# A change to a kernel

A Trainium2 kernel in raw Bass. Each change is traced through the code before it is run; then its result is given, and at the end why.

## The inputs

From the reference program:

~~~python
kernel_name = 'mk_macaron_d1_jaxref_r8_9af003'
~~~

The reference program's inputs, by name, type and shape:

~~~text
L0_attn_x: float32 [4, 1024, 128]
L0_attn_Wq: float32 [128, 128]
L0_attn_Wk: float32 [128, 64]
L0_attn_Wv: float32 [128, 64]
L0_attn_memory: float32 [64, 64]
L0_attn_memory_norm: float32 [64]
L0_attn_memory_weight: float32 [1]
L0_ffn_w_gate: int32 [384, 128]
L0_ffn_w_up: int32 [384, 128]
L0_ffn_w_down: int32 [128, 384]
~~~

## The kernel

This version passes the check below.

~~~python
from contextlib import ExitStack
import concourse.bass as bass
from concourse import mybir
P = 128
B, S, D = 4, 1024, 128
HEADS_KV, GROUP, DH = 8, 2, 8
KV = HEADS_KV * DH
HID = 384
KH = HID // P
CH = 512
TPC = CH // P
CHUNKS = B * S // CH
TILES = S // P
PAIRS = B * HEADS_KV
PARTS = 3
QROWS = PARTS * PARTS * DH
MAXROW = 96
SLOTS = 4
LEAD = 3
WARM_UP = 14
LN_EPS = 1e-5
FFN_SCALE = 1.0 / 127.0
TANH_SCALE = 0.5 * FFN_SCALE
Y_SCALE = 0.5 * 0.5 * FFN_SCALE ** 3
SM_SCALE = float(DH) ** -0.5
VW = DH + 1
VPAD = 32
MCOLS = GROUP * PARTS * TILES
def build(nc, x, wq, wk, wv, memory, memory_norm, memory_weight, wg_t, wu_t, wd_t, out):
    f32, bf16, i32 = mybir.dt.float32, mybir.dt.bfloat16, mybir.dt.int32
    ALU, ACT, AX = mybir.AluOpType, mybir.ActivationFunctionType, mybir.AxisListType
    q_spill = nc.dram_tensor("q_spill", [PAIRS * GROUP * DH, PARTS, S], bf16, kind="Internal").ap()
    k_spill = nc.dram_tensor("k_spill", [PAIRS * DH, PARTS, S], bf16, kind="Internal").ap()
    x_rows = x.rearrange("b (t p) d -> p (b t) d", p=P)
    out_rows = out.rearrange("b (t p) d -> p (b t) d", p=P)
    ctx = ExitStack()
    with ctx:
        def sb(name, shape, dt=f32):
            return ctx.enter_context(nc.sbuf_tensor(name, shape, dt))
        def bank(name):
            return ctx.enter_context(nc.psum_tensor(name, [P, 512], f32))
        def sem(name):
            return ctx.enter_context(nc.semaphore(name))
        ident = sb("ident", [P, P])
        ident_b = sb("ident_b", [P, P], bf16)
        wq_s, wk_s, wv_s = sb("wq_s", [P, D]), sb("wk_s", [P, KV]), sb("wv_s", [P, KV])
        mem_s = sb("mem_s", [P, D])
        norm_s = sb("norm_s", [P, GROUP])
        w_int = sb("w_int", [P, 3, HID], i32)
        w_f = sb("w_f", [P, 3, HID])
        mw = sb("mw", [P, 1])
        mix = sb("mix", [P, 6])
        w_col, omw_col = mix[:, 4:5], mix[:, 5:6]
        x_n = sb("x_n", [P, 2, TPC, D])
        x_r = sb("x_r", [P, 2, TPC, D])
        st6 = sb("st6", [P, 2, TPC, 6])
        mv = sb("mv", [P, 2, TPC, 2])
        rstd = sb("rstd", [P, 2, 4, TPC])
        neg_half, neg_one = sb("neg_half", [P, TPC]), sb("neg_one", [P, TPC])
        x_hat = sb("x_hat", [P, 2, TPC, D])
        x_t = sb("x_t", [P, 2, CH])
        th = sb("th", [P, 2, CH])
        gated = sb("gated", [P, 2, CH])
        hid = sb("hid", [P, 2, KH, CH])
        out_c = sb("out_c", [P, 2, TPC, D])
        x1_c = sb("x1_c", [P, 2, TPC, D])
        st6b = sb("st6b", [P, TPC, 6])
        mvb = sb("mvb", [P, TPC, 2])
        rstdb = sb("rstdb", [P, 4, TPC])
        xn_hat = sb("xn_hat", [P, TPC, D])
        xn_t = sb("xn_t", [P, CH])
        q_p = sb("q_p", [P, 2, PARTS, CH], bf16)
        k_p = sb("k_p", [KV, 2, PARTS, CH], bf16)
        q_r, k_r = sb("q_r", [P, CH]), sb("k_r", [KV, CH])
        q_neg, q_exp, q_elu = sb("q_neg", [P, CH]), sb("q_exp", [P, CH]), sb("q_elu", [P, CH])
        r_den = sb("r_den", [P, 2, TPC * GROUP])
        a_mem = sb("a_mem", [P, TPC, D])
        v_all = sb("v_all", [P, PAIRS, TILES * VW])
        xm = sb("xm", [P, PAIRS, TILES, GROUP * DH])
        q_op = sb("q_op", [P, SLOTS, GROUP, S], bf16)
        k_op = sb("k_op", [P, SLOTS, S], bf16)
        mx = sb("mx", [P, 2, GROUP, TILES, 2])
        m16 = sb("m16", [P, 2, GROUP, TILES])
        m_neg, m_res = sb("m_neg", [P, GROUP, TILES]), sb("m_res", [P, GROUP, TILES])
        m_parts = sb("m_parts", [P, 2, PARTS, GROUP, TILES], bf16)
        m_rows = sb("m_rows", [MCOLS, 2, P], bf16)
        probs = sb("probs", [P, 2, 2 * GROUP, 512])
        v9 = sb("v9", [P, 2, TILES, VPAD])
        o_t = sb("o_t", [P, 2, 512])
        o_s = sb("o_s", [P, 2, 4, 4, VW])
        r_sum = sb("r_sum", [P, 2, 4, 4])
        r_mix = sb("r_mix", [P, 4, 4])
        omw_16 = sb("omw_16", [P, 4, 4])
        o_n = sb("o_n", [P, 4, 4, DH])
        banks = [bank(f"bank{n}") for n in range(8)]
        gate_b, up_b = (banks[0], banks[2]), (banks[1], banks[3])
        tr_b, y_b, q_b, k_b = banks[4], banks[5], banks[6], banks[7]
        a_b, t_b, pv_b, misc_b = banks[0:3], banks[3:6], banks[6], banks[7]
        xn_in, xr_in = [sem("xn_in0"), sem("xn_in1")], [sem("xr_in0"), sem("xr_in1")]
        w_loaded = sem("w_loaded")
        mem_loaded, mw_loaded = sem("mem_loaded"), sem("mw_loaded")
        zeroed, ones_set, ident_set, op_set = sem("zeroed"), sem("ones_set"), sem("ident_set"), sem("op_set")
        w_cast, mw_exp, mix_step = sem("w_cast"), sem("mw_exp"), sem("mix_step")
        class FfnSems:
            def __init__(self, tag):
                self.src, self.ln, self.root, self.xhat = (sem(f"{tag}_{n}") for n in ("src", "ln", "root", "xhat"))
                self.scale = sem(f"{tag}_scale")
                self.xt_ps, self.xt, self.gu, self.th = (sem(f"{tag}_{n}") for n in ("xt_ps", "xt", "gu", "th"))
                self.gated, self.hidden, self.y, self.res = (
                    sem(f"{tag}_{n}") for n in ("gated", "hidden", "y", "res"))
        f1, f3 = FfnSems("ffn1"), FfnSems("ffn2")
        ln2, root2, scale2 = sem("ln2"), sem("root2"), sem("scale2")
        xn_ready, xn_ps, xn_sb = sem("xn_ready"), sem("xn_ps"), sem("xn_sb")
        q_ps, k_ps, v_ps, v_sb = sem("q_ps"), sem("k_ps"), sem("v_ps"), sem("v_sb")
        q1_done, q_res, q2_done, q3_done = sem("q1_done"), sem("q_res"), sem("q2_done"), sem("q3_done")
        k1_done, k_res, k2_done, k3_done = sem("k1_done"), sem("k_res"), sem("k2_done"), sem("k3_done")
        q_min, q_expd, q_elud, am_ps = sem("q_min"), sem("q_expd"), sem("q_elud"), sem("am_ps")
        am_step, am_done, xm_done = sem("am_step"), sem("am_done"), sem("xm_done")
        spilled = [sem("spilled0"), sem("spilled1")]
        loaded = [sem(f"loaded{s}") for s in range(SLOTS)]
        a_ready, a_used, m_max, m_split, m_ps, m_sb, m_in = (
            sem(n) for n in ("a_ready", "a_used", "m_max", "m_split", "m_ps", "m_sb", "m_in"))
        t_ready, p_ready, pv_done, pv_sb = (sem(n) for n in ("t_ready", "p_ready", "pv_done", "pv_sb"))
        v9_ready, o_ps, o_sb, o_rec, o_norm, xm_added = (
            sem(n) for n in ("v9_ready", "o_ps", "o_sb", "o_rec", "o_norm", "xm_added"))
        stored = [sem("stored0"), sem("stored1")]
        waits_passed = sem("waits_passed")
        CREDIT = 16
        LOADS = GROUP + PARTS
        block = ctx.enter_context(nc.Block())
        def at(n, c, k):
            return c * n + k
        def chunk(pair, h, k):
            d, h = divmod(h + k, 2)
            there = not isinstance(pair, int) or 0 <= 2 * (pair + d) + h < CHUNKS
            return (pair + d, h) if there else None
        def do(step, pair, h, k, *more):
            c = chunk(pair, h, k)
            if c is not None:
                step(*c, *more)
        def later(pair, h, n):
            return not isinstance(pair, int) or 2 * pair + h >= n
        def chunk_loop(eng, body):
            for pair in (-1, 0):
                body(pair, 0)
                body(pair, 1)
            with eng.Fori(1, CHUNKS // 2 - 1) as pair:
                body(pair, 0)
                body(pair, 1)
            body(CHUNKS // 2 - 1, 0)
            body(CHUNKS // 2 - 1, 1)
        def phase3_loop(eng, body):
            body(0, 0)
            body(0, 1)
            with eng.Fori(1, CHUNKS // 2 - 1) as pair:
                body(pair, 0)
                body(pair, 1)
            body(CHUNKS // 2 - 1, 0)
            body(CHUNKS // 2 - 1, 1)
        def attention_loop(eng, body, before_last=None):
            body(0, True, False)
            with eng.Fori(1, PAIRS // SLOTS - 1) as it:
                body(it, False, False)
            if before_last:
                before_last()
            body(PAIRS // SLOTS - 1, False, True)
        def wait_alone(eng, semaphore, count):
            eng.wait_ge(semaphore, count)
            if not isinstance(count, int):
                eng.sem_inc(waits_passed, 1)
        def ahead(i):
            return (1, i + LEAD) if i + LEAD < TILES else (2, i + LEAD - TILES)
        @block.sync
        def _(sp):
            def rows_of(pair, h):
                return x_rows[:, bass.ds(pair * (2 * TPC) + h * TPC, TPC), :]
            def load_n(pair, h):
                if later(pair, h, 2):
                    sp.wait_ge(f1.xhat, at(2, pair, h - 1))
                sp.dma_start(x_n[:, h, :, :], rows_of(pair, h)).then_inc(xn_in[h], 16)
            def load_r(pair, h):
                if later(pair, h, 2):
                    sp.wait_ge(f1.res, at(2, pair, h - 1))
                sp.dma_start(x_r[:, h, :, :], rows_of(pair, h)).then_inc(xr_in[h], 16)
            def load_pair(J, slot):
                R = DH * PARTS
                for g in range(GROUP):
                    v = q_spill[bass.ds(J * (GROUP * DH) + g * DH, DH), :, :]
                    sp.dma_start(q_op[0:QROWS, slot, g, :],
                                 bass.AP(v.tensor, v.offset, [[0, PARTS], [S, R], [1, S]])).then_inc(loaded[slot], 16)
                for a in range(PARTS):
                    v = k_spill[bass.ds(J * DH, DH), a, :]
                    sp.dma_start(k_op[R * a:R * a + R, slot, :],
                                 bass.AP(v.tensor, v.offset, [[PARTS * S, DH], [0, PARTS], [1, S]])
                                 ).then_inc(loaded[slot], 16)
            def spill(pair, h):
                sp.wait_ge(q3_done, at(2, pair, h + 1))
                sp.dma_start(q_spill[bass.ds(pair * P, P), :, h * CH:(h + 1) * CH],
                             q_p[:, h, :, :]).then_inc(spilled[h], 16)
                sp.wait_ge(k3_done, at(2, pair, h + 1))
                sp.dma_start(k_spill[bass.ds(pair * KV, KV), :, h * CH:(h + 1) * CH],
                             k_p[:, h, :, :]).then_inc(spilled[h], 16)
            def phase1(pair, h):
                do(load_n, pair, h, 3)
                do(load_r, pair, h, 1)
                do(spill, pair, h, -2)
            load_n(0, 0)
            load_n(0, 1)
            sp.dma_start(mw[:, :], bass.AP(memory_weight.tensor, memory_weight.offset, [[0, P], [1, 1]])
                         ).then_inc(mw_loaded, 16)
            load_r(0, 0)
            sp.dma_start(wq_s[:, :], wq).then_inc(mem_loaded, 16)
            sp.dma_start(wk_s[:, :], wk).then_inc(mem_loaded, 16)
            sp.dma_start(wv_s[:, :], wv).then_inc(mem_loaded, 16)
            sp.wait_ge(zeroed, 1)
            for g in range(GROUP):
                sp.dma_start(mem_s[KV * g:KV * g + KV, KV * g:KV * g + KV], memory).then_inc(mem_loaded, 16)
                sp.dma_start(norm_s[KV * g:KV * g + KV, g:g + 1],
                             memory_norm.rearrange("(n a) -> n a", a=1)).then_inc(mem_loaded, 16)
            load_n(1, 0)
            phase1(0, 0)
            phase1(0, 1)
            with sp.Fori(1, CHUNKS // 2 - 2) as pair:
                phase1(pair, 0)
                phase1(pair, 1)
            for c in range(CHUNKS - 4, CHUNKS):
                phase1(*divmod(c, 2))
            sp.wait_ge(op_set, 3)
            for h in range(2):
                sp.wait_ge(spilled[h], CREDIT + 32)
            for s in range(SLOTS - 1):
                load_pair(s, s)
            spill(CHUNKS // 2 - 1, 0)
            spill(CHUNKS // 2 - 1, 1)
            def m_to_operand(K, slot, par):
                sp.wait_ge(m_sb, at(1, K, 1))
                sp.dma_start(q_op[MAXROW:MAXROW + PARTS, slot, :, :].rearrange("a g (t p) -> a (g t) p", p=P),
                             m_rows[:, par, :]).then_inc(m_in, 16)
            m_to_operand(0, 0, 0)
            for h in range(2):
                sp.wait_ge(spilled[h], CREDIT + 32 * B)
            def pairs(it, first, last):
                for u in range(SLOTS):
                    J = it * SLOTS + u
                    if not (last and u > 0):
                        if not (first and u == 0):
                            sp.wait_ge(t_ready, at(32, J, 0))
                        load_pair(J + SLOTS - 1, (u + SLOTS - 1) % SLOTS)
                    if not (last and u == SLOTS - 1):
                        m_to_operand(J + 1, (u + 1) % SLOTS, (u + 1) % 2)
            attention_loop(sp, pairs)
            def store(pair, h):
                sp.wait_ge(f3.res, at(2, pair, h + 1))
                sp.dma_start(out_rows[:, bass.ds(pair * (2 * TPC) + h * TPC, TPC), :],
                             out_c[:, h, :, :]).then_inc(stored[h], 16)
            with sp.Fori(0, CHUNKS // 2) as pair:
                store(pair, 0)
                store(pair, 1)
            for h in range(2):
                sp.wait_ge(stored[h], 16 * (CHUNKS // 2))
        @block.gpsimd
        def _(pool):
            for h in range(2):
                pool.sem_inc(spilled[h], CREDIT)
            pool.memset(neg_half[:, :], -0.5)
            pool.memset(neg_one[:, :], -1.0)
            pool.memset(mem_s[:, :], 0.0)
            pool.memset(norm_s[:, :], 0.0).then_inc(zeroed, 1)
            pool.memset(ident[:, :], 0.0)
            pool.memset(ident_b[:, :], 0.0).then_inc(ident_set, 1)
            pool.wait_ge(ident_set, 1)
            for m in (ident, ident_b):
                pool.affine_select(out=m[:, :], in_=m[:, :], compare_op=ALU.not_equal, fill=1.0, base=0,
                                   pattern=[[-1, P]], channel_multiplier=1).then_inc(ident_set, 1)
            def x1_plus_memory(pair, h):
                wait_alone(pool, am_done, at(2, pair, h + 1))
                dst = xm[:, bass.ds(pair * HEADS_KV, HEADS_KV), h * TPC:(h + 1) * TPC, :]
                for m in range(TPC):
                    i = pool.tensor_tensor(
                        dst[:, :, m, :], a_mem[:, m, :].rearrange("p (j e) -> p j e", j=HEADS_KV),
                        x1_c[:, h, m, :].rearrange("p (j e) -> p j e", j=HEADS_KV), ALU.add)
                i.then_inc(xm_done, 1)
            def scale_and_bias(agg, rs, steps, n, ready):
                pool.tensor_scalar(rs[:, 0, :], agg[:, :, 1], LN_EPS, None, ALU.add)
                pool.tensor_tensor(rs[:, 2, :], agg[:, :, 0], neg_one[:, :], ALU.mult).then_inc(steps, 1)
                wait_alone(pool, steps, n + 1)
                pool.tensor_tensor(rs[:, 1, :], rs[:, 0, :], neg_half[:, :], ALU.pow).then_inc(steps, 1)
                wait_alone(pool, steps, n + 2)
                pool.tensor_tensor(rs[:, 3, :], rs[:, 2, :], rs[:, 1, :], ALU.mult).then_inc(ready, 1)
            def ffn_scale(f, pair, h):
                wait_alone(pool, f.ln, at(4, pair, 2 * h + 2))
                scale_and_bias(mv[:, h, :, :], rstd[:, h, :, :], f.root, at(4, pair, 2 * h), f.scale)
            def ffn1_scale(pair, h):
                ffn_scale(f1, pair, h)
            def proj_scale(pair, h):
                wait_alone(pool, ln2, at(4, pair, 2 * h + 2))
                scale_and_bias(mvb, rstdb, root2, at(4, pair, 2 * h), scale2)
            def phase1(pair, h):
                do(proj_scale, pair, h, -1)
                do(x1_plus_memory, pair, h, -2)
                do(ffn1_scale, pair, h, 2)
            pool.memset(v_all[:, :, :], 1.0).then_inc(ones_set, 1)
            chunk_loop(pool, phase1)
            pool.memset(v9[:, :, :, :], 0.0)
            phase1(CHUNKS // 2, 0)
            phase1(CHUNKS // 2, 1)
            def split_max(K, par):
                wait_alone(pool, m_max, at(1, K, 1))
                pool.tensor_scalar(m_neg[:, :, :], m16[:, par, :, :], -1.0, None, ALU.mult).then_inc(m_split, 1)
                wait_alone(pool, m_split, at(5, K, 1))
                pool.tensor_copy(m_parts[:, par, 0, :, :], m_neg[:, :, :]).then_inc(m_split, 1)
                wait_alone(pool, m_split, at(5, K, 2))
                pool.tensor_tensor(m_res[:, :, :], m_neg[:, :, :], m_parts[:, par, 0, :, :],
                                   ALU.subtract).then_inc(m_split, 1)
                wait_alone(pool, m_split, at(5, K, 3))
                pool.tensor_copy(m_parts[:, par, 1, :, :], m_res[:, :, :]).then_inc(m_split, 1)
                wait_alone(pool, m_split, at(5, K, 4))
                pool.tensor_tensor(m_parts[:, par, 2, :, :], m_res[:, :, :], m_parts[:, par, 1, :, :],
                                   ALU.subtract).then_inc(m_split, 1)
            def values(J, par):
                pool.tensor_copy(v9[:, par, :, 0:VW], v_all[:, J, :].rearrange("p (t e) -> p t e", t=TILES)
                                 if isinstance(J, int) else
                                 v_all[:, bass.ds(J, 1), :].rearrange("p a (t e) -> p (a t) e", t=TILES)
                                 ).then_inc(v9_ready, 1)
            def add_attention(J, par):
                wait_alone(pool, o_rec, at(1, J, 1))
                pool.tensor_tensor(r_mix[:, :, :], r_sum[:, par, :, :], omw_16[:, :, :], ALU.mult).then_inc(o_norm, 1)
                wait_alone(pool, o_norm, at(2, J, 1))
                pool.tensor_tensor(o_n[:, :, :, :], o_s[:, par, :, :, 0:DH],
                                   r_mix[:, :, :].unsqueeze(3).broadcast_to([P, 4, 4, DH]), ALU.mult
                                   ).then_inc(o_norm, 1)
                wait_alone(pool, o_norm, at(2, J, 2))
                for g in range(GROUP):
                    dst = xm[:, bass.ds(J, 1), :, DH * g:DH * g + DH].rearrange("p a (h c) d -> p (a h) c d", h=2)
                    i = pool.tensor_tensor(dst, dst, o_n[:, :, 2 * g:2 * g + 2, :].rearrange("p c h d -> p h c d"),
                                           ALU.add)
                i.then_inc(xm_added, 1)
            wait_alone(pool, v_sb, CHUNKS)
            values(0, 0)
            split_max(0, 0)
            def pairs(it, first, last):
                for u in range(SLOTS):
                    J = it * SLOTS + u
                    if not (last and u == SLOTS - 1):
                        if not (first and u == 0):
                            wait_alone(pool, pv_done, at(1, J, 0))
                        values(J + 1, (u + 1) % 2)
                    if last and u == SLOTS - 1:
                        gather_x2(1, 0)
                    if not (first and u == 0):
                        add_attention(J - 1, (u - 1) % 2)
                    if not (last and u == SLOTS - 1):
                        split_max(J + 1, (u + 1) % 2)
                    if last and u in (0, 1, 3):
                        ffn_scale(f3, *divmod((0, 1, None, 2)[u], 2))
            def before_last():
                gather_x2(0, 0)
                gather_x2(0, 1)
            def gather_x2(pair, h):
                if later(pair, h, 2):
                    wait_alone(pool, f3.xhat, at(2, pair, h - 1))
                wait_alone(pool, xm_added, at(HEADS_KV, pair, HEADS_KV))
                src = xm[:, bass.ds(pair * HEADS_KV, HEADS_KV), h * TPC:(h + 1) * TPC, :]
                for m in range(TPC):
                    i = pool.tensor_copy(x_n[:, h, m, :].rearrange("p (j e) -> p j e", j=HEADS_KV), src[:, :, m, :])
                i.then_inc(f3.src, 1)
            attention_loop(pool, pairs, before_last)
            gather_x2(1, 1)
            add_attention(PAIRS - 1, 1)
            ffn_scale(f3, 1, 1)
            with pool.Fori(2, CHUNKS // 2) as pair:
                for h in range(2):
                    gather_x2(pair, h)
                    ffn_scale(f3, pair, h)
        @block.scalar
        def _(act):
            for n, w in enumerate((wg_t, wu_t)):
                act.dma_start(w_int[:, n, :], w).then_inc(w_loaded, 16)
            act.dma_start(w_int[:, 2, :].rearrange("p (k d) -> p k d", k=KH),
                          wd_t.rearrange("(k p) d -> p k d", p=P)).then_inc(w_loaded, 16)
            def normalise(src, dst, rs, ready, tiles=range(TPC)):
                for m in tiles:
                    i = act.activation(dst[:, m, :], src[:, m, :], ACT.Identity, bias=rs[:, 3, m:m + 1],
                                       scale=rs[:, 1, m:m + 1])
                if tiles[-1] == TPC - 1:
                    i.then_inc(ready, 1)
            def ffn_normalise(f, pair, h, tiles=range(TPC)):
                act.wait_ge(f.scale, at(2, pair, h + 1))
                if later(pair, h, 2):
                    act.wait_ge(f.xt_ps, at(2, pair, h - 1))
                normalise(x_n[:, h, :, :], x_hat[:, h, :, :], rstd[:, h, :, :], f.xhat, tiles)
            def proj_normalise(pair, h):
                act.wait_ge(scale2, at(2, pair, h + 1))
                if later(pair, h, 1):
                    act.wait_ge(xn_ps, at(2, pair, h))
                normalise(x1_c[:, h, :, :], xn_hat, rstdb, xn_ready)
            def ffn_xt(f, pair, h, src=tr_b):
                act.wait_ge(f.xt_ps, at(2, pair, h + 1))
                act.activation(x_t[:, h, :], src[:, :], ACT.Copy).then_inc(f.xt, 1)
            def ffn_tanh(f, pair, h, k):
                n = KH * h + k
                act.wait_ge(f.gu, at(2 * KH, pair, n + 1))
                if later(pair, h, 1) or k == 2:
                    act.wait_ge(f.hidden, at(2 * KH, pair, n - 1))
                act.activation(th[:, n % 2, :], gate_b[n % 2][:, :], ACT.Tanh, scale=TANH_SCALE).then_inc(f.th, 1)
            def proj_xn(pair, h):
                act.wait_ge(xn_ps, at(2, pair, h + 1))
                act.activation(xn_t[:, :], tr_b[:, :], ACT.Copy).then_inc(xn_sb, 1)
            def proj_first(pair, h):
                act.wait_ge(spilled[h], at(32, pair, CREDIT))
                act.wait_ge(q_ps, at(2, pair, h + 1))
                act.activation(q_p[:, h, 0, :], q_b[:, :], ACT.Copy).then_inc(q1_done, 1)
                act.wait_ge(k_ps, at(2, pair, h + 1))
                act.activation(k_p[:, h, 0, :], k_b[0:KV, :], ACT.Copy).then_inc(k1_done, 1)
                act.wait_ge(v_ps, at(2, pair, h + 1))
                if isinstance(pair, int) and pair == 0 and h == 0:
                    act.wait_ge(ones_set, 1)
                for m in range(TPC):
                    o = (h * TPC + m) * VW
                    i = act.activation(v_all[:, bass.ds(pair * HEADS_KV, HEADS_KV), o:o + DH],
                                       tr_b[:, KV * m:KV * m + KV].rearrange("p (j d) -> p j d", d=DH), ACT.Copy)
                i.then_inc(v_sb, 1)
            def proj_second(pair, h):
                act.wait_ge(q_min, at(2, pair, h + 1))
                act.activation(q_exp[:, :], q_neg[:, :], ACT.Exp).then_inc(q_expd, 1)
                act.wait_ge(q_res, at(2, pair, h + 1))
                act.activation(q_p[:, h, 1, :], q_r[:, :], ACT.Copy).then_inc(q2_done, 1)
                act.wait_ge(k_res, at(2, pair, h + 1))
                act.activation(k_p[:, h, 1, :], k_r[:, :], ACT.Copy).then_inc(k2_done, 1)
            def phase1(pair, h):
                if isinstance(pair, int) and 2 * pair + h == 0:
                    act.wait_ge(mw_loaded, 16)
                    act.activation(mix[:, 0:1], mw[:, :], ACT.Exp, scale=-1.0)
                    act.activation(mix[:, 1:2], mw[:, :], ACT.Exp).then_inc(mw_exp, 1)
                do(lambda *c: ffn_tanh(f1, *c, 1), pair, h, 0)
                do(lambda *c: ffn_xt(f1, *c), pair, h, 1)
                do(lambda *c: ffn_tanh(f1, *c, 2), pair, h, 0)
                do(proj_normalise, pair, h, -1)
                do(lambda *c: ffn_tanh(f1, *c, 0), pair, h, 1)
                do(proj_xn, pair, h, -1)
                do(proj_first, pair, h, -1)
                do(proj_second, pair, h, -1)
                do(lambda *c: ffn_normalise(f1, *c), pair, h, 2)
            chunk_loop(act, phase1)
            phase1(CHUNKS // 2, 0)
            def max_rows(K, par):
                act.wait_ge(m_ps, at(1, K, 1))
                act.activation(m_rows[:, par, :], misc_b[:, :].bitcast(bf16)[0:MCOLS, 0:P], ACT.Copy
                               ).then_inc(m_sb, 1)
            def sums_out(J, par):
                act.wait_ge(o_ps, at(1, J, 1))
                act.activation(o_s[:, par, :, :, :],
                               misc_b[:, :].rearrange("p (c q e) -> p c q e", c=4, q=4)[:, :, :, 0:VW],
                               ACT.Copy).then_inc(o_sb, 1)
            def pv_out(J, par):
                act.wait_ge(pv_done, at(1, J, 1))
                act.activation(o_t[:, par, :], pv_b[:, :], ACT.Copy).then_inc(pv_sb, 1)
            max_rows(0, 0)
            def pairs(it, first, last):
                for u in range(SLOTS):
                    J = it * SLOTS + u
                    for i in range(TILES):
                        for q in range(2 * GROUP):
                            act.wait_ge(t_ready, at(32, J, 4 * i + q + 1))
                            act.activation(probs[:, i % 2, q, :], t_b[(4 * i + q) % 3][:, :], ACT.Exp,
                                           scale=SM_SCALE).then_inc(p_ready, 1)
                            if i == 2 and q == 1 and not (first and u == 0):
                                sums_out(J - 1, (u - 1) % 2)
                            if i == 6 and q == 1 and not (last and u == SLOTS - 1):
                                max_rows(J + 1, (u + 1) % 2)
                        if i == 0 and not (first and u == 0):
                            pv_out(J - 1, (u - 1) % 2)
                        if last and u in (1, 2) and i < TPC:
                            ffn_normalise(f3, 0, u - 1, range(i, i + 1))
                        if last and u == 2 and i == 5:
                            ffn_xt(f3, 0, 0, banks[2])
                        if last and u == 2 and i == 7:
                            ffn_tanh(f3, 0, 0, 0)
            attention_loop(act, pairs)
            pv_out(PAIRS - 1, 1)
            def phase3(pair, h):
                ffn_tanh(f3, pair, h, 1)
                if isinstance(pair, int) and 2 * pair + h == 0:
                    sums_out(PAIRS - 1, 1)
                do(lambda *c: ffn_xt(f3, *c), pair, h, 1)
                ffn_tanh(f3, pair, h, 2)
                do(lambda *c: ffn_tanh(f3, *c, 0), pair, h, 1)
                do(lambda *c: ffn_normalise(f3, *c), pair, h, 2)
            phase3_loop(act, phase3)
        @block.vector
        def _(dve):
            def moments(src, s6, agg, steps, n):
                for m in range(TPC):
                    i = dve.bn_stats(s6[:, m, :], src(m))
                i.then_inc(steps, 1)
                wait_alone(dve, steps, n + 1)
                for m in range(TPC):
                    i = dve.bn_aggr(agg[:, m, :], s6[:, m, :])
                i.then_inc(steps, 1)
            def ffn_moments(f, pair, h):
                if later(pair, h, 2):
                    dve.wait_ge(f.xhat, at(2, pair, h - 1))
                if f is f1:
                    dve.wait_ge(xn_in[h], at(16, pair, 16))
                else:
                    dve.wait_ge(f.src, at(2, pair, h + 1))
                moments(lambda m: x_n[:, h, m, :], st6[:, h, :, :], mv[:, h, :, :], f.ln, at(4, pair, 2 * h))
            def ffn_hidden(f, pair, h, k):
                n = KH * h + k
                dve.wait_ge(f.th, at(2 * KH, pair, n + 1))
                dve.scalar_tensor_tensor(gated[:, n % 2, :], th[:, n % 2, :], 1.0, gate_b[n % 2][:, :],
                                         ALU.add, ALU.mult).then_inc(f.gated, 1)
                dve.wait_ge(f.gated, at(2 * KH, pair, n + 1))
                dve.tensor_tensor(hid[:, h, k, :], gated[:, n % 2, :], up_b[n % 2][:, :],
                                  ALU.mult).then_inc(f.hidden, 1)
            def ffn_residual(f, pair, h):
                dve.wait_ge(f.y, at(2, pair, h + 1))
                if f is f1:
                    dve.wait_ge(xr_in[h], at(16, pair, 16))
                    if later(pair, h, 2):
                        dve.wait_ge(xm_done, at(2, pair, h - 1))
                    dve.scalar_tensor_tensor(x1_c[:, h, :, :].rearrange("p t d -> p (t d)"), y_b[:, :], Y_SCALE,
                                             x_r[:, h, :, :].rearrange("p t d -> p (t d)"), ALU.mult, ALU.add
                                             ).then_inc(f.res, 1)
                else:
                    if later(pair, h, 2):
                        dve.wait_ge(stored[h], at(16, pair, 0))
                    for m in range(TPC):
                        x2 = xm[:, bass.ds(pair * HEADS_KV, HEADS_KV), h * TPC + m, :]
                        i = dve.scalar_tensor_tensor(
                            out_c[:, h, m, :].rearrange("p (j e) -> p j e", j=HEADS_KV),
                            y_b[:, P * m:P * m + P].rearrange("p (j e) -> p j e", j=HEADS_KV), Y_SCALE, x2,
                            ALU.mult, ALU.add)
                    i.then_inc(f.res, 1)
            def proj_moments(pair, h):
                dve.wait_ge(f1.res, at(2, pair, h + 1))
                if later(pair, h, 1):
                    dve.wait_ge(xn_ready, at(2, pair, h))
                moments(lambda m: x1_c[:, h, m, :], st6b, mvb[:, :, :], ln2, at(4, pair, 2 * h))
            def proj_residues(pair, h):
                dve.wait_ge(q1_done, at(2, pair, h + 1))
                dve.tensor_scalar(q_neg[:, :], q_b[:, :], 0.0, None, ALU.min).then_inc(q_min, 1)
                dve.tensor_tensor(q_r[:, :], q_b[:, :], q_p[:, h, 0, :], ALU.subtract).then_inc(q_res, 1)
                dve.wait_ge(k1_done, at(2, pair, h + 1))
                dve.tensor_tensor(k_r[:, :], k_b[0:KV, :], k_p[:, h, 0, :], ALU.subtract).then_inc(k_res, 1)
            def proj_thirds(pair, h):
                dve.wait_ge(q_expd, at(2, pair, h + 1))
                dve.scalar_tensor_tensor(q_elu[:, :], q_exp[:, :], -1.0, q_b[:, :], ALU.add, ALU.max
                                         ).then_inc(q_elud, 1)
                dve.wait_ge(q2_done, at(2, pair, h + 1))
                dve.tensor_tensor(q_p[:, h, 2, :], q_r[:, :], q_p[:, h, 1, :], ALU.subtract).then_inc(q3_done, 1)
                dve.wait_ge(k2_done, at(2, pair, h + 1))
                dve.tensor_tensor(k_p[:, h, 2, :], k_r[:, :], k_p[:, h, 1, :], ALU.subtract).then_inc(k3_done, 1)
            def memory_read(pair, h):
                dve.wait_ge(am_ps, at(2, pair, h + 1))
                dve.reciprocal(r_den[:, 0, :], k_b[:, 0:TPC * GROUP]).then_inc(am_step, 1)
                dve.wait_ge(am_step, at(4, pair, 2 * h + 1))
                dve.tensor_scalar(r_den[:, 1, :], r_den[:, 0, :], w_col, None, ALU.mult).then_inc(am_step, 1)
                dve.wait_ge(am_step, at(4, pair, 2 * h + 2))
                if isinstance(pair, int) and 2 * pair + h == CHUNKS - 1:
                    dve.wait_ge(xm_done, CHUNKS - 1)
                dve.tensor_tensor(a_mem[:, :, :].rearrange("p t (g e) -> p (t g) e", g=GROUP),
                                  q_b[:, :].rearrange("p (n e) -> p n e", e=KV),
                                  r_den[:, 1, :].unsqueeze(2).broadcast_to([P, TPC * GROUP, KV]),
                                  ALU.mult).then_inc(am_done, 1)
            def mixing_weights():
                dve.wait_ge(mw_exp, 1)
                dve.tensor_scalar(mix[:, 2:4], mix[:, 0:2], 1.0, None, ALU.add).then_inc(mix_step, 1)
                dve.wait_ge(mix_step, 1)
                dve.reciprocal(mix[:, 4:6], mix[:, 2:4]).then_inc(mix_step, 1)
                dve.wait_ge(mix_step, 2)
                dve.tensor_copy(omw_16[:, :, :].rearrange("p a b -> p (a b)"), omw_col.broadcast_to([P, 16])
                                ).then_inc(mix_step, 1)
            ZROW = QROWS // 32 * 32
            dve.memset(k_op[ZROW:MAXROW, :, :], 0.0).then_inc(op_set, 1)
            ffn_moments(f1, 0, 0)
            ffn_moments(f1, 0, 1)
            dve.wait_ge(w_loaded, 16 * 3)
            dve.tensor_copy(w_f[:, :, :], w_int[:, :, :]).then_inc(w_cast, 1)
            dve.memset(q_op[ZROW:MAXROW, :, :, :], 0.0).then_inc(op_set, 1)
            dve.memset(k_op[MAXROW:MAXROW + PARTS, :, :], 1.0).then_inc(op_set, 1)
            def phase1(pair, h):
                if isinstance(pair, int) and 2 * pair + h == 0:
                    mixing_weights()
                do(proj_thirds, pair, h, -2)
                do(lambda *c: ffn_hidden(f1, *c, 1), pair, h, 0)
                do(lambda *c: ffn_hidden(f1, *c, 2), pair, h, 0)
                do(memory_read, pair, h, -2)
                if not (isinstance(pair, int) and pair < 0):
                    do(lambda *c: ffn_moments(f1, *c), pair, h, 2)
                do(lambda *c: ffn_hidden(f1, *c, 0), pair, h, 1)
                do(lambda *c: ffn_residual(f1, *c), pair, h, 0)
                do(proj_residues, pair, h, -1)
                do(proj_moments, pair, h, 0)
            def row_maxima(K, par, st, quarters=range(2 * GROUP)):
                for q in quarters:
                    n = 4 * st + q
                    dve.wait_ge(a_ready, at(32, K, n + 1))
                    dve.tensor_reduce(mx[:, par, q // 2, st, q % 2:q % 2 + 1], a_b[n % 3][:, :], AX.X, ALU.max
                                      ).then_inc(a_used, 1)
            def whole_maxima(K, par):
                dve.wait_ge(a_used, at(32, K, 32))
                dve.tensor_reduce(m16[:, par, :, :], mx[:, par, :, :, :], AX.X, ALU.max).then_inc(m_max, 1)
            def reciprocals(J, par):
                dve.wait_ge(o_sb, at(1, J, 1))
                dve.reciprocal(r_sum[:, par, :, :], o_s[:, par, :, :, DH]).then_inc(o_rec, 1)
            def first_maxima(start, end):
                for n in range(start, end):
                    row_maxima(0, 0, n // 4, [n % 4])
            chunk_loop(dve, phase1)
            before, last = (CHUNKS // 2 - 1, 0), (CHUNKS // 2 - 1, 1)
            proj_thirds(*before)
            first_maxima(0, 3)
            memory_read(*before)
            first_maxima(3, 5)
            proj_residues(*last)
            first_maxima(5, 8)
            proj_thirds(*last)
            first_maxima(8, 14)
            memory_read(*last)
            first_maxima(14, 4 * TILES)
            whole_maxima(0, 0)
            for st in range(LEAD):
                row_maxima(1, 1, st)
            def pairs(it, first, last):
                for u in range(SLOTS):
                    J = it * SLOTS + u
                    for i in range(TILES):
                        n, st = ahead(i)
                        if not (last and u + n >= SLOTS):
                            row_maxima(J + n, (u + n) % 2, st)
                            if st == TILES - 1:
                                whole_maxima(J + n, (u + n) % 2)
                        if i == 3 and not (first and u == 0):
                            reciprocals(J - 1, (u - 1) % 2)
                        if last and i == 4 and u in (0, 1, 3):
                            ffn_moments(f3, *divmod((0, 1, None, 2)[u], 2))
                        if last and u == 3 and i == 1:
                            ffn_hidden(f3, 0, 0, 0)
            attention_loop(dve, pairs)
            def phase3(pair, h):
                ffn_hidden(f3, pair, h, 1)
                if isinstance(pair, int) and 2 * pair + h == 0:
                    reciprocals(PAIRS - 1, 1)
                if not (isinstance(pair, int) and 2 * pair + h == 0):
                    do(lambda *c: ffn_moments(f3, *c), pair, h, 2)
                ffn_hidden(f3, pair, h, 2)
                do(lambda *c: ffn_hidden(f3, *c, 0), pair, h, 1)
                ffn_residual(f3, pair, h)
            phase3_loop(dve, phase3)
        @block.tensor
        def _(pe):
            mm = pe.matmul
            def ffn_transpose(f, pair, h, dst=tr_b):
                pe.wait_ge(f.xhat, at(2, pair, h + 1))
                if f is f1 and later(pair, h, 3):
                    pe.wait_ge(v_sb, at(2, pair, h - 2))
                for m in range(TPC):
                    i = pe.transpose(dst[:, P * m:P * m + P], x_hat[:, h, m, :], ident[:, :])
                i.then_inc(f.xt_ps, 1)
            def ffn_up(f, pair, h, k):
                n = KH * h + k
                if f is f1 and isinstance(pair, int) and 2 * pair + h + k == 0:
                    pe.wait_ge(w_cast, 1)
                if k == 0:
                    pe.wait_ge(f.xt, at(2, pair, h + 1))
                if later(pair, h, 1) or k == 2:
                    pe.wait_ge(f.hidden, at(2 * KH, pair, n - 1))
                mm(gate_b[n % 2][:, :], w_f[:, 0, P * k:P * k + P], x_t[:, h, :], start=True, stop=True)
                mm(up_b[n % 2][:, :], w_f[:, 1, P * k:P * k + P], x_t[:, h, :], start=True, stop=True).then_inc(f.gu, 1)
            def ffn_down(f, pair, h):
                if later(pair, h, 1):
                    pe.wait_ge(f.res, at(2, pair, h))
                for blocks in (range(KH - 1), range(KH - 1, KH)):
                    pe.wait_ge(f.hidden, at(2 * KH, pair, KH * h + blocks[-1] + 1))
                    for m in range(TPC):
                        for k in blocks:
                            i = mm(y_b[:, P * m:P * m + P], hid[:, h, k, P * m:P * m + P], w_f[:, 2, P * k:P * k + P],
                                   start=(m == 0 and k == 0), stop=(m == TPC - 1 and k == KH - 1))
                i.then_inc(f.y, 1)
            def proj_transpose(pair, h):
                pe.wait_ge(xn_ready, at(2, pair, h + 1))
                for m in range(TPC):
                    i = pe.transpose(tr_b[:, P * m:P * m + P], xn_hat[:, m, :], ident[:, :])
                i.then_inc(xn_ps, 1)
            def proj(pair, h):
                pe.wait_ge(xn_sb, at(2, pair, h + 1))
                if later(pair, h, 1):
                    pe.wait_ge(am_done, at(2, pair, h))
                mm(q_b[:, :], wq_s[:, :], xn_t[:, :], start=True, stop=True).then_inc(q_ps, 1)
                mm(k_b[0:KV, :], wk_s[:, :], xn_t[:, :], start=True, stop=True).then_inc(k_ps, 1)
                for m in range(TPC):
                    i = mm(tr_b[:, KV * m:KV * m + KV], xn_t[:, P * m:P * m + P], wv_s[:, :], start=True, stop=True)
                i.then_inc(v_ps, 1)
            def memory_product(pair, h):
                pe.wait_ge(q_elud, at(2, pair, h + 1))
                pe.wait_ge(q3_done, at(2, pair, h + 1))
                pe.wait_ge(k_res, at(2, pair, h + 1))
                for m in range(TPC):
                    mm(q_b[:, P * m:P * m + P], q_elu[:, P * m:P * m + P], mem_s[:, :], start=True, stop=True)
                    i = mm(k_b[:, GROUP * m:GROUP * (m + 1)], q_elu[:, P * m:P * m + P], norm_s[:, :],
                           start=True, stop=True)
                i.then_inc(am_ps, 1)
            pe.wait_ge(ident_set, 3)
            for _ in range(WARM_UP):
                mm(misc_b[:, 0:P], ident[:, :], ident[:, :], start=True, stop=True)
            def phase1(pair, h):
                do(lambda *c: ffn_up(f1, *c, 1), pair, h, 0)
                do(lambda *c: ffn_up(f1, *c, 2), pair, h, 0)
                do(lambda *c: ffn_transpose(f1, *c), pair, h, 1)
                if isinstance(pair, int) and pair == 0 and h == 1:
                    pe.wait_ge(mem_loaded, 16 * 7)
                do(memory_product, pair, h, -2)
                do(lambda *c: ffn_up(f1, *c, 0), pair, h, 1)
                do(proj_transpose, pair, h, -1)
                do(lambda *c: ffn_down(f1, *c), pair, h, 0)
                do(proj, pair, h, -1)
            def max_scores(it, u, J, n, st, q):
                K, slot = J + n, (u + n) % SLOTS
                idx = 4 * st + q
                if idx == 0:
                    pe.wait_ge(loaded[slot], at(LOADS * 16, it + (u + n) // SLOTS, LOADS * 16))
                if not (isinstance(K, int) and K == 0 and idx < 3):
                    pe.wait_ge(a_used, at(32, K, (-1, 0, -2)[idx] if idx < 3 else idx - 2))
                g, half = q // 2, q % 2
                mm(a_b[idx % 3][:, :], q_op[0:MAXROW, slot, g, P * st:P * st + P],
                   k_op[0:MAXROW, slot, 512 * half:512 * half + 512], start=True, stop=True).then_inc(a_ready, 1)
            def scores(J, u, i, q):
                idx = 4 * i + q
                if idx == 0:
                    pe.wait_ge(m_in, at(16, J, 16))
                if not (isinstance(J, int) and J == 0 and idx < 3):
                    pe.wait_ge(p_ready, at(32, J, (-1, 0, -2)[idx] if idx < 3 else idx - 2))
                g, half = q // 2, q % 2
                mm(t_b[idx % 3][:, :], k_op[0:MAXROW + PARTS, u, P * i:P * i + P],
                   q_op[0:MAXROW + PARTS, u, g, 512 * half:512 * half + 512], start=True, stop=True
                   ).then_inc(t_ready, 1)
            def weigh_values(J, par, i):
                pe.wait_ge(p_ready, at(32, J, 4 * i + 4))
                if i == 0:
                    pe.wait_ge(v9_ready, at(1, J, 1))
                    if not (isinstance(J, int) and J == 0):
                        pe.wait_ge(pv_sb, at(1, J, 0))
                for q in range(2 * GROUP):
                    m = mm(pv_b[VPAD * q:VPAD * q + VPAD, :], v9[:, par, i, :], probs[:, i % 2, q, :],
                           start=(i == 0), stop=(i == TILES - 1))
                if i == TILES - 1:
                    m.then_inc(pv_done, 1)
            def transpose_max(K, par):
                if not (isinstance(K, int) and K < 2):
                    pe.wait_ge(o_sb, at(1, K, -1))
                wait_alone(pe, m_split, at(5, K, 5))
                pe.transpose(misc_b[:, :].bitcast(bf16)[0:MCOLS, 0:P],
                             m_parts[:, par, :, :, :].rearrange("p a g t -> p (a g t)"), ident_b[:, :]
                             ).then_inc(m_ps, 1)
            def transpose_sums(J, par):
                pe.wait_ge(pv_sb, at(1, J, 1))
                if not (isinstance(J, int) and J == PAIRS - 1):
                    pe.wait_ge(m_sb, at(1, J, 2))
                else:
                    pe.wait_ge(o_sb, PAIRS - 1)
                for c in range(4):
                    i = pe.transpose(misc_b[:, P * c:P * c + P], o_t[:, par, P * c:P * c + P], ident[:, :])
                i.then_inc(o_ps, 1)
            chunk_loop(pe, phase1)
            pe.wait_ge(f1.hidden, KH * CHUNKS)
            before, last = (CHUNKS // 2 - 1, 0), (CHUNKS // 2 - 1, 1)
            def first_scores(start, end):
                for n in range(start, end):
                    max_scores(0, 0, 0, n // (4 * TILES), n // 4 % TILES, n % 4)
            first_scores(0, 3)
            memory_product(*before)
            proj_transpose(*last)
            first_scores(3, 5)
            proj(*last)
            first_scores(5, 11)
            memory_product(*last)
            first_scores(11, 4 * (TILES + LEAD - 1))
            pe.wait_ge(am_done, CHUNKS)
            pe.wait_ge(v_sb, CHUNKS)
            transpose_max(0, 0)
            first_scores(4 * (TILES + LEAD - 1), 4 * (TILES + LEAD))
            def pairs(it, first, last):
                for u in range(SLOTS):
                    J = it * SLOTS + u
                    for i in range(TILES):
                        n, st = ahead(i)
                        if i == 2 and not (first and u == 0):
                            transpose_sums(J - 1, (u - 1) % 2)
                        if i == 6 and not (last and u == SLOTS - 1):
                            transpose_max(J + 1, (u + 1) % 2)
                        for q in range(2 * GROUP):
                            scores(J, u, i, q)
                            if not (last and u + n >= SLOTS):
                                max_scores(it, u, J, n, st, q)
                        if i > 0:
                            weigh_values(J, u % 2, i - 1)
                        elif not (first and u == 0):
                            weigh_values(J - 1, (u - 1) % 2, TILES - 1)
                        if last and u == 2 and i == 5:
                            pe.wait_ge(a_used, 32 * PAIRS)
                            ffn_transpose(f3, 0, 0, banks[2])
                        if last and u == 2 and i == 6:
                            ffn_up(f3, 0, 0, 0)
            attention_loop(pe, pairs)
            weigh_values(PAIRS - 1, 1, TILES - 1)
            def phase3(pair, h):
                ffn_up(f3, pair, h, 1)
                if isinstance(pair, int) and 2 * pair + h == 0:
                    transpose_sums(PAIRS - 1, 1)
                do(lambda *c: ffn_transpose(f3, *c), pair, h, 1)
                ffn_up(f3, pair, h, 2)
                do(lambda *c: ffn_up(f3, *c, 0), pair, h, 1)
                ffn_down(f3, pair, h)
            phase3_loop(pe, phase3)
def kernel(L0_attn_x, L0_attn_Wq, L0_attn_Wk, L0_attn_Wv, L0_attn_memory, L0_attn_memory_norm,
           L0_attn_memory_weight, L0_ffn_w_gate, L0_ffn_w_up, L0_ffn_w_down):
    import numpy as np
    import concourse.bacc as bacc
    from concourse.bass_utils import run_bass_kernel_spmd
    arrays = {
        "x": L0_attn_x, "wq": L0_attn_Wq, "wk": L0_attn_Wk, "wv": L0_attn_Wv, "memory": L0_attn_memory,
        "memory_norm": L0_attn_memory_norm, "memory_weight": L0_attn_memory_weight,
        "wg_t": np.asarray(L0_ffn_w_gate).T, "wu_t": np.asarray(L0_ffn_w_up).T, "wd_t": np.asarray(L0_ffn_w_down).T,
    }
    arrays = {n: np.ascontiguousarray(a) for n, a in arrays.items()}
    nc = bacc.Bacc("TRN2", target_bir_lowering=False, num_devices=1)
    args = [nc.dram_tensor(n, a.shape, mybir.dt.from_np(a.dtype), kind="ExternalInput").ap()
            for n, a in arrays.items()]
    out = nc.dram_tensor("out", (B, S, D), mybir.dt.float32, kind="ExternalOutput").ap()
    build(nc, *args, out)
    run = run_bass_kernel_spmd(nc, [arrays], core_ids=[0])
    return run.results[0]["out"]
~~~

## The check

Each version is built for the chip and then run in the instruction-level simulator with its race detector on. The run must end, and the outputs must be finite and agree with the reference within bounds. A version can fail by a data race, a semaphore race, a deadlock, NaN or inf, wrong values, a read of memory that it has not written, or a refusal by the build. The simulator fills memory that was never written with NaN and refuses most reads of bytes that still belong to an earlier tile. The race detector takes semaphore waits and drains, with what follows from them, as order. Queue order serves between TensorE's matmuls and transposes, except in the row-tile case below; on another engine it does not order a compute instruction's write after an earlier compute instruction's read, whatever the distance. It also counts as data races, when nothing orders them, two engines on one PSUM bank and 32-partition quadrant, reads included; two matmuls from different row tiles of one tiling mode into one bank and quadrant; and two Pool instructions in which different Q7 cores both read or both write the same 16 partitions, the cores being counted from each operand's start partition. A wait on an engine's compute instruction covers its earlier compute instructions. Most reads of SBUF or PSUM bytes last written under another tensor's name are refused, padding included.

## Change 1, to the kernel above

~~~diff
--- before.py
+++ after.py
@@ -15,6 +15,7 @@
 PARTS = 3
 QROWS = PARTS * PARTS * DH
 MAXROW = 96
+ZROW = QROWS // 32 * 32
 SLOTS = 4
 LEAD = 3
 WARM_UP = 14
@@ -260,6 +261,11 @@
                 sp.wait_ge(stored[h], 16 * (CHUNKS // 2))
         @block.gpsimd
         def _(pool):
+            def constant_rows():
+                pool.memset(q_op[:, :, :, :], 0.0).then_inc(op_set, 1)
+                pool.wait_ge(op_set, 2)
+                pool.memset(k_op[MAXROW:P, :, :], 1.0).then_inc(op_set, 1)
+                pool.wait_ge(op_set, 3)
             for h in range(2):
                 pool.sem_inc(spilled[h], CREDIT)
             pool.memset(neg_half[:, :], -0.5)
@@ -299,6 +305,8 @@
                 do(proj_scale, pair, h, -1)
                 do(x1_plus_memory, pair, h, -2)
                 do(ffn1_scale, pair, h, 2)
+                if isinstance(pair, int) and 2 * pair + h == -1:
+                    constant_rows()
             pool.memset(v_all[:, :, :], 1.0).then_inc(ones_set, 1)
             chunk_loop(pool, phase1)
             pool.memset(v9[:, :, :, :], 0.0)
@@ -571,14 +579,11 @@
                 dve.wait_ge(mix_step, 2)
                 dve.tensor_copy(omw_16[:, :, :].rearrange("p a b -> p (a b)"), omw_col.broadcast_to([P, 16])
                                 ).then_inc(mix_step, 1)
-            ZROW = QROWS // 32 * 32
             dve.memset(k_op[ZROW:MAXROW, :, :], 0.0).then_inc(op_set, 1)
             ffn_moments(f1, 0, 0)
             ffn_moments(f1, 0, 1)
             dve.wait_ge(w_loaded, 16 * 3)
             dve.tensor_copy(w_f[:, :, :], w_int[:, :, :]).then_inc(w_cast, 1)
-            dve.memset(q_op[ZROW:MAXROW, :, :, :], 0.0).then_inc(op_set, 1)
-            dve.memset(k_op[MAXROW:MAXROW + PARTS, :, :], 1.0).then_inc(op_set, 1)
             def phase1(pair, h):
                 if isinstance(pair, int) and 2 * pair + h == 0:
                     mixing_weights()
~~~

### Trace

1. The hunks, in order.
- Constants: `ZROW = QROWS // 32 * 32` becomes a module name.
- Pool head: a helper `constant_rows()` is defined. It sets `q_op` (all partitions) to 0 and `k_op[MAXROW:P]` to 1, with two increments of `op_set` and waits for 2 and 3.
- Pool `phase1`: calls the helper when `2 * pair + h == -1`.
- Vector: drops its local `ZROW`, the memset of `q_op[ZROW:MAXROW]` and the memset of `k_op[MAXROW:MAXROW + PARTS]`, with their two increments of `op_set`.

2. `ZROW`: QROWS = 3*3*8 = 72, and 72 // 32 * 32 = 64, the old value. The remaining user, `dve.memset(k_op[ZROW:MAXROW, :, :], 0.0)`, finds the global name, and nothing in that function assigns it any more. It still writes partitions 64 to 95.

3. How often does the helper run? `chunk_loop` calls body(-1,0), body(-1,1), body(0,0), body(0,1), then the register loop for pairs 1 and 2, then pair 3. The index values are -2, -1, 0, 1. Inside `Fori` the pair is not an int, so the test fails there. Pair 3 gives 6 and 7, and the two trailing calls with pair 4 give 8 and 9. It runs exactly once, after `ffn1_scale` of chunk (0,1).

4. Can the count of `op_set` be ambiguous? There are three increments: D from the Vector memset of `k_op[64:96]`, P1 from the `q_op` memset and P2 from the `k_op[96:128]` memset. P2 is issued after `pool.wait_ge(op_set, 2)`, so only D and P1 together can satisfy that wait, in either arrival order. The value 3 needs all three, for Pool and for `sp.wait_ge(op_set, 3)` alike. Nothing clears the semaphore and nobody waits for 1. No wait here has two sets of increments that meet it.

5. Could it hang? D is Vector's first instruction and has no wait before it. Pool reaches the helper after `ffn_scale` of chunks 0 and 1, which needs `f1.ln` from `ffn_moments(f1, 0, 0)` and `(0, 1)`. Those need `xn_in`, loaded by SP before any `op_set` wait. SP's wait for 3 comes after its phase 1 loop, and Pool's path to the helper needs nothing that SP issues after it. The chain ends.

6. Pool cores: the `q_op` memset starts at partition 0, so core 6 writes partitions 96 to 111. The `k_op` memset starts at 96, so, counted from its start, core 0 takes 96 to 111 and core 1 takes 112 to 127. Is that the Q7 overlap? The Trainium skill's GPSIMD page says that consecutive Pool instructions are no barrier between cores and that a wait on the producer's completion semaphore is needed where one reads partitions that a different core wrote in the one before. `pool.wait_ge(op_set, 2)` requires P1, which is attached to the `q_op` memset and covers the earlier Pool instructions too. `pool.wait_ge(op_set, 3)` likewise separates the second memset from every later Pool instruction. Both sides are fenced.

7. Legality: both are SBUF bf16 memsets; Pool touches no PSUM. `k_op[MAXROW:P]` starts at 96 and spans 32 partitions, within 128. No allocation grows.

8. Does the wider `q_op` memset overwrite loaded data? `load_pair` writes `q_op[0:72]` and `k_op[0:72]`, and the first `load_pair` stands after `sp.wait_ge(op_set, 3)`. `m_to_operand` writes `q_op[96:99]` still later. No DMA touches either tensor before the wait, and PE reads neither before `loaded[slot]`. The order runs memset, SP wait, DMA, `loaded`, PE.

9. Are all rows that are read written? `max_scores` reads rows 0 to 95: `q_op` rows 72 to 95 come from Pool's zeros and `k_op` rows 72 to 95 from Vector's zeros. `scores` reads up to row 98: `k_op` rows 96 to 98 are ones, and `q_op` rows 96 to 98 come from `m_rows`, guarded by `m_in`. Slot 3, first loaded inside `pairs`, was covered by the same memsets. Products in rows 72 to 95 stay 0*0. Rows 99 to 127 are unread.

10. Vector and Pool write `k_op` at the same time perhaps, but on partitions 64–95 and 96–127, so the bytes are disjoint. On Vector, the removed memsets had no waits of their own; `w_f` copy is now followed by `mixing_weights`, which waits on `mw_exp` and touches other tensors. PE learns of `w_f` through `w_cast`, unchanged.

11. Weighing: no fault was found. The riskiest new access is the `k_op[MAXROW:P]` memset with its shifted core mapping, and `pool.wait_ge(op_set, 2)` before it and `pool.wait_ge(op_set, 3)` after it close it. The forecast is a pass with unchanged values.

Verdict before the run: it passes the check (chance of passing: 94 in 100).

### Result

The version passed the check.

## Why change 1 passed

A near version failed with a data race:

~~~text
RaceCondition: Serialization hazard (Pool instruction with Q7 core 4 writing SBUF partitions 64-79 then Pool instruction with Q7 core 0 writing SBUF partitions 64-79): the earlier instruction is Pool instruction #22 and engine Pool is only synchronized with Pool instructions through #21 when the current instruction issues; two Q7 cores both reading, or both writing, the same 16 SBUF partitions at the same time can corrupt data and hang the Pool engine (seen on trn2 hardware). Make the Pool engine wait for the earlier instruction's completion before it issues the current one.
Earlier instruction:
[cut]
~~~

From that version to this one:

~~~diff
--- before.py
+++ after.py
@@ -263,6 +263,8 @@
         def _(pool):
             def constant_rows():
-                pool.memset(q_op[ZROW:MAXROW, :, :, :], 0.0).then_inc(op_set, 1)
-                pool.memset(k_op[MAXROW:MAXROW + PARTS, :, :], 1.0).then_inc(op_set, 1)
+                pool.memset(q_op[:, :, :, :], 0.0).then_inc(op_set, 1)
+                pool.wait_ge(op_set, 2)
+                pool.memset(k_op[MAXROW:P, :, :], 1.0).then_inc(op_set, 1)
+                pool.wait_ge(op_set, 3)
             for h in range(2):
                 pool.sem_inc(spilled[h], CREDIT)
~~~

The easiest place to break was the mapping of Q7 cores to partitions on Pool. The rule comes from the message: two cores may not both write the same 16 partitions unless Pool waits between the instructions. Cores are counted from each operand's start.

In the near version, the helper began with `pool.memset(q_op[ZROW:MAXROW, :, :, :], 0.0)`, which starts at 64, so core 0 writes 64-79. The Pool instruction before it, #22, had core 4 on 64-79, so it started at 0. It is likely the last `tensor_tensor` of `scale_and_bias`, which Pool does not wait for; the message does not name it.

Now `pool.memset(q_op[:, :, :, :], 0.0)` starts at 0, so each core keeps its own 16 partitions and needs no wait against that neighbour. The `k_op[MAXROW:P, :, :]` memset still starts at 96, putting core 0 where core 6 just wrote. `pool.wait_ge(op_set, 2)` closes this: only Vector's increment and the `q_op` memset's can make 2. `pool.wait_ge(op_set, 3)` does the same for the next Pool instruction. Removing either wait alone was not run.

On a chip. No chip run of this version is shown, and a pass in the simulator leaves that open.

The trace in hindsight. The forecast was right. Step 6 decided it: it counted cores from partition 96 and closed both sides of the `k_op` memset by waits. It left implicit that the new start 0 makes the `q_op` memset agree with its predecessor, which is what the near version lacked.

Step 10 is false twice. "write `k_op` at the same time perhaps": `pool.wait_ge(op_set, 2)` needs Vector's memset increment, so Vector's write is complete first. "now followed by `mixing_weights`": at index -1 `ffn_hidden(f1, 0, 0, 0)` comes first, waiting on `f1.th`; `mixing_weights` runs at index 0. Neither affects the result. The pass settles the fencing doubt in the simulator only.

To carry over. When memsets move to Pool, count each one's Q7 cores from its own start partition and compare with the Pool instructions before and after it, not only the adjacent ones; where the mapping shifts, look for a wait on the earlier instruction's completion.
